# A change to a kernel

A Trainium2 kernel in Tile. Each change is traced through the code before it is run; then its result is given, and at the end why.

## The inputs

From the reference program:

~~~python
kernel_name = 'mk_cond_resid_d1_seqx_r2_c37050'
_drawn_inputs = setup_inputs
def setup_inputs(seed: int=0):
    np.random.seed(seed)
    _w = jnp.asarray
    def _rec_inputs():
        import jax
        import jax.numpy as jnp
        _rk = jax.random.key(seed)
        x = 7.22e-05 + 1 * jax.random.normal(jax.random.fold_in(_rk, 1), (8, 512, 1024), jnp.float32)
        _lenS = 512 - jax.random.randint(jax.random.fold_in(_rk, 7), (8,), 0, max(1, 512 // 4) + 1, jnp.int32)
        _lenS2 = 512 - jax.random.randint(jax.random.fold_in(_rk, 8), (8,), 0, max(1, 512 // 4) + 1, jnp.int32)
        cond_2048 = jax.random.bernoulli(jax.random.fold_in(_rk, 11), 0.5063, (8, 1024)).astype(jnp.float32)
        return (x, cond_2048)
    x, cond_2048 = _rec_inputs()
    def _L0_cond_setup():
        import jax, jax.numpy as jnp
        import numpy as np
        NH = 8
        NEG = -1e+30
        key = jax.random.key(seed)
        k1, k2, k3, k4 = jax.random.split(key, 4)
        B, D, T = (4, 512, 1024)
        x = jax.random.normal(k1, (B, D, T), dtype=jnp.float32)
        mask = jax.random.randint(k2, (B, T), 0, 2).astype(jnp.float32)
        lim = float(np.sqrt(6.0 / (D + D)))
        Wq = jax.random.uniform(k3, (D, D), dtype=jnp.float32, minval=-lim, maxval=lim)
        Wo = jax.random.uniform(k4, (D, D), dtype=jnp.float32, minval=-lim, maxval=lim)
        return {'x': x, 'mask': mask, 'Wq': Wq, 'Wo': Wo}
    _L0_cond_all = _L0_cond_setup()
    _L0_cond_in = {k: v for k, v in _L0_cond_all.items() if k in ('Wq', 'Wo')}
    del _L0_cond_all
    return {'x': x, 'cond_2048': cond_2048, 'L0_cond_Wq': _L0_cond_in['Wq'], 'L0_cond_Wo': _L0_cond_in['Wo']}
def setup_inputs(seed=0):
    import zlib
    import numpy as np
    out = dict(_drawn_inputs(seed))
    spreads = {}
    factors = {}
    for name, (base, spread) in spreads.items():
        noise = np.random.default_rng([zlib.crc32(name.encode()), seed]).standard_normal(out[name].shape)
        drawn = base * np.exp(spread * noise) if base else spread * noise
        out[name] = jnp.asarray(drawn.astype(out[name].dtype))
    for name, factor in factors.items():
        out[name] = (out[name] * factor).astype(out[name].dtype)
    return out
~~~

## The kernel

This version passes the check below. Parts that the changes do not touch are left out, as marked.

~~~python
import math
from collections import defaultdict, deque
from contextlib import ExitStack
import concourse.bass as bass
import concourse.tile as tile
from concourse import mybir
from concourse.masks import make_identity
from concourse._compat import with_exitstack
F32 = mybir.dt.float32
I32 = mybir.dt.int32
AF = mybir.ActivationFunctionType
ALU = mybir.AluOpType
AX = mybir.AxisListType
PSUM = bass.MemoryType.PSUM
DRAM = bass.MemoryType.DRAM
NH = 8
NEG = -1e30
BIG = 3.0e38
Q = 32
SHORT = 536
LONG = 576
TINY = 1e-26
@with_exitstack
def attention_of_all_tokens(ctx, tc, x, mask, out, ident, wqT, woT):
    nc = tc.nc
    B, D, T = x.shape
    P = 128
    DK = D // NH
    SCALE = 1.0 / math.sqrt(DK)
    ND = D // P
    NT = T // P
    NB = 512
    NN = T // NB
    G = NB // P
    A = P // Q
    sb = ctx.enter_context(tc.tile_pool(name="gsb", bufs=2))
    ps = ctx.enter_context(tc.tile_pool(name="gps", bufs=2, space=PSUM))
    dr = ctx.enter_context(tc.tile_pool(name="gdr", bufs=2, space=DRAM))
    def bank(name):
        return ps.tile([P, NB], F32, tag="t", name=name, bufs=4)
    xs, cqs, ncs, npens = {}, {}, {}, {}
    def load_batch(b):
        xs[b] = []
        for c in range(ND):
            xt = sb.tile([P, T], F32, tag="x", name=f"x_{b}_{c}", bufs=ND)
            nc.sync.dma_start(xt, x[b, c * P : (c + 1) * P, :])
            xs[b].append(xt)
    def load_mask(b):
        cq = sb.tile([P, NT], F32, tag="cq", name=f"cq_{b}")
        with nc.allow_non_contiguous_dma(reason="a column of the mask"):
            nc.sync.dma_start(cq, mask[b].rearrange("(t p) -> p t", p=P))
        n = sb.tile([P, NB], F32, tag="nc", name=f"nc_{b}")
# ... lines 53 to 58 left out
        npen = sb.tile([P, T], F32, tag="npen", name=f"npen_{b}")
# ... lines 60 to 63 left out
    def prep_tasks(b, pr):
        nm = f"{b}_{pr}"
        qT = sb.tile([P, T], F32, tag="qT", name=f"qT_{nm}", bufs=1)
        def project(n):
# ... lines 68 to 80 left out
            for h in range(2):
                rows = slice(h * DK, (h + 1) * DK)
                q2 = sb.tile([P, T], F32, tag="q2", name=f"q2_{nm}_{h}", bufs=3)
# ... lines 84 to 86 left out
                k2 = sb.tile([P, NB], F32, tag="k2", name=f"k2_{nm}_{h}", bufs=3)
                nc.gpsimd.tensor_tensor(k2, q2[:, 0:NB], ncs[b], ALU.mult)
                q2s[b, pr, h], k2s[b, pr, h] = q2, k2
        def values():
            v = sb.tile([P, T], F32, tag="v", name=f"v_{nm}", bufs=1)
            nc.vector.transpose(
                v.rearrange("p (j b) -> p b j", j=Q), qT.rearrange("p (b j) -> p b j", j=Q)
            )
            vds[b, pr] = dr.tile([P, T], F32, tag="vd", name=f"vd_{nm}", bufs=3)
            nc.sync.dma_start(vds[b, pr], v)
        return [lambda n=n: project(n) for n in range(NN)] + [values]
    vds = {}
    def spread(b, pr, h):
        if (b, pr) not in vds:
            return
        v4 = sb.tile([P, DK, T // Q], F32, tag="v4", name=f"v4_{b}_{pr}_{h}", bufs=2)
        for a in range(A):
            nc.sync.dma_start(
                v4[a * Q : (a + 1) * Q, :, :].rearrange("i (d j) b -> i d (j b)", d=2),
                vds[b, pr][h * DK : (h + 1) * DK, :].rearrange("(d i) n -> i d n", i=Q),
            )
        v4s[b, pr, h] = v4
    es, rs, sums, ris, tes, rbs, cTs, avs = {}, {}, {}, {}, {}, {}, {}, {}
    def scores(u):
# ... lines 111 to 113 left out
        s = ps.tile([P, T], F32, tag="s", name=f"s_{nm}")
# ... lines 115 to 123 left out
        if c == 0:
            sums[b, pr, h] = sb.tile([P, NT], F32, tag="sum", name=f"sum_{nm}")
            rs[b, pr, h] = sb.tile([P, T // Q, NT, Q], F32, tag="r", name=f"r_{nm}")
        e = sb.tile([P, T], F32, tag="e", name=f"e_{nm}", bufs=3)
        least = sb.tile([P, 1], F32, tag="least", name=f"least_{nm}", bufs=4)
# ... lines 129 to 134 left out
        es[u] = e
    def turn(u):
        b, pr, h, c = u
        nc.vector.transpose(
            rs[b, pr, h][:, :, c, :], es.pop(u).rearrange("p (b j) -> p b j", j=Q)
        )
    def invert(head):
        ris[head] = sb.tile([P, NT], F32, tag="ri", name="ri_%d_%d_%d" % head)
        nc.vector.reciprocal(ris[head], sums.pop(head))
    def shares(head):
# ... lines 145 to 149 left out
        rt = sb.tile([NT, P], F32, tag="rt", name=f"rt_{nm}")
        nc.scalar.copy(rt, pt[:NT, :P])
        row = dr.tile([NT, P], F32, tag="row", name=f"row_{nm}")
        nc.sync.dma_start(row, rt)
        if h == 0:
            rbs[b, pr] = sb.tile([P, T], F32, tag="rb", name=f"rb_{nm}", bufs=1)
# ... lines 156 to 159 left out
    def attend(head, part):
# ... lines 161 to 180 left out
        if h == 0:
            tes[b, pr] = [
                sb.tile([P, NT, A, Q], F32, tag=f"te{m}", name=f"te{m}_{nm}", bufs=1)
                for m in range(2)
            ]
            cTs[b, pr] = [
                sb.tile([P, NB], F32, tag="cT", name=f"cT_{nm}_{n}", bufs=10) for n in range(NN)
# ... lines 188 to 207 left out
    def output(b, ec, n):
        nm = f"{b}_{ec}_{n}"
        cols = slice(n * NB, (n + 1) * NB)
        xr = sb.tile([P, NB], F32, tag="xr", name=f"xr_{nm}")
        nc.sync.dma_start(xr, x[b, ec * P : (ec + 1) * P, cols])
        po = bank(f"po_{nm}")
# ... lines 214 to 221 left out
        o = sb.tile([P, NB], F32, tag="o", name=f"o_{nm}")
# ... lines 223 to 270 left out
def attention_of_kept_tokens(ctx, tc, x, mask, wq, wo, out, ident, wqT, woT, verdict, flag):
    nc = tc.nc
    B, D, T = x.shape
    P = 128
    DK = D // NH
    SCALE = 1.0 / math.sqrt(DK)
    ND = D // P
    NT = T // P
    NB = 512
    NN = T // NB
    G = NB // P
    A = P // Q
    NQ = 4
    NC = -(-LONG // P)
    LAST = NC - 1
    LP = LAST * P
    W = NC * P
    assert LP < SHORT < LONG == LP + DK and DK == P // 2
    NK = KH = END = 0
    sizes, places = [], []
    heads = [slice(h * DK, (h + 1) * DK) for h in range(2)]
    def fit_to(n):
        nonlocal NK, KH, END
        NK, KH, END = n, n // 2, n - LP
        assert max(Q, END) in (Q, DK)
        sizes[:] = [P] * LAST + [END]
        places[:] = [slice(END + c * P, END + (c + 1) * P) for c in range(LAST)] + [slice(0, END)]
    sb = ctx.enter_context(tc.tile_pool(name="fsb", bufs=2))
    ps = ctx.enter_context(tc.tile_pool(name="fps", bufs=2, space=PSUM))
    dr = ctx.enter_context(tc.tile_pool(name="fdr", bufs=2, space=DRAM))
    keep = ctx.enter_context(tc.tile_pool(name="keep", bufs=1))
    quadrant = keep.tile([P, A], F32, name="quadrant")
    within = keep.tile([P, Q], F32, name="within")
    key = keep.tile([P, NC], F32, name="key")
    kept = keep.tile([P, B], F32, name="kept")
    origin = keep.tile([P, B, NT], I32, name="origin")
    placed = keep.tile([P, B, NT], F32, name="placed")
    block_origin = keep.tile([P, NT], I32, name="block_origin")
    pads = keep.tile([P, B, NC], F32, name="pads")
    pens = keep.tile([P, B, NC], F32, name="pens")
    blanks = keep.tile([P, B, NC], F32, name="blanks")
    low = keep.tile([P, 2, LAST], F32, name="low")
    lowest = keep.tile([P, DK], F32, name="lowest")
    sums = [keep.tile([P, 2, NC], F32, name=f"sums_{i}") for i in range(2)]
    ris = [keep.tile([P, Q], F32, name=f"ris_{i}") for i in range(2)]
    homes = [keep.tile([B * NT, P], F32, name=f"home_{i}") for i in range(2)]
    seen = {}
    ranks = dr.tile([B * NT, P], F32, name="ranks", bufs=1)
    rows_of_x = [dr.tile([T + 1, D], F32, name=f"xd_{b}", bufs=1) for b in range(B)]
    def bank(name, tag="t"):
        return ps.tile([P, NB], F32, tag=tag, name=name, bufs=2)
# ... lines 322 to 324 left out
    def load_piece(b, r, d, queue=None):
        if r == 0 and d == 0:
            xs[b] = []
        if d == 0:
            xs[b].append(sb.tile([P, ND, NB], F32, tag="x", name=f"x_{b}_{r}", bufs=NN))
        rows = x[b, d * P : (d + 1) * P, r * NB : (r + 1) * NB]
        (queue or nc.sync).dma_start(xs[b][r][:, d, :], rows)
    def turn_first(i):
        n = T // NQ
        if i == 0:
            seen["xt"] = sb.tile([P, D // Q, T // A], F32, tag="whole", name="xt_0", bufs=1)
        xt = seen["xt"].rearrange("p k n -> p (k n)").rearrange("p (k c) -> p k c", c=P)
        xt = xt[:, i * n // Q : (i + 1) * n // Q, :]
        r, at = divmod(i * n, NB)
# ... lines 339 to 342 left out
        for a in range(A):
            rows = rows_of_x[0][:T, a * P : (a + 1) * P]
            to = rows.rearrange("(a k t) c -> a t k c", a=A, t=Q)[i]
            (nc.sync, nc.gpsimd)[a % 2].dma_start(to, xt[a * Q : (a + 1) * Q, :, :])
    def turn(b, i):
        n = T // NQ
        r, at = divmod(i * n, NB)
        xt = sb.tile([P, n // Q, P], F32, tag="xt", name=f"xt_{b}_{i}", bufs=2)
# ... lines 351 to 354 left out
        def store():
            for a in range(A):
                rows = rows_of_x[b][:T, a * P : (a + 1) * P]
                if b < B - 1:
                    to = rows.rearrange("(k a t) c -> a t k c", a=A, t=Q)[i]
                else:
                    to = rows.rearrange("(a k t) c -> a t k c", a=A, t=Q)[i]
                nc.sync.dma_start(to, xt[a * Q : (a + 1) * Q, :, :])
        stores[1].append(store)
    def end_rows(b, queue=None):
        (queue or nc.gpsimd).dma_start(
            rows_of_x[b][T, :].rearrange("(a f) -> a f", a=Q), seen["zero"]
        )
    def add_features(b, i):
        r, d = divmod(i, ND)
        if i == 0:
            xbars[b] = (sb if b else keep).tile([P, ND, NN], F32, tag=f"xbar_{min(b, 1)}", name=f"xbar_{b}")
        junk = sb.tile([P, NB], F32, tag="junka", name=f"junka_{b}_{i}", bufs=1)
        nc.scalar.activation(junk, xs[b][r][:, d, :], AF.Copy, accum_out=xbars[b][:, d, r : r + 1])
    def mean_of(b):
        total = sb.tile([P, ND], F32, tag="total", name=f"total_{b}")
        nc.vector.tensor_tensor(total, xbars[b][:, :, 0], xbars[b][:, :, 1], ALU.add)
        xmeans[b] = sb.tile([P, ND, A], F32, tag="mean", name=f"mean_{b}")
        nc.vector.tensor_tensor(
            xmeans[b],
            total.unsqueeze(2).to_broadcast([P, ND, A]),
            quadrant.unsqueeze(1).to_broadcast([P, ND, A]),
            ALU.mult,
        )
    def place_ranks(b):
        rank = sb.tile([P, T], F32, tag="rank", name=f"rank_{b}", bufs=1)
        found = sb.tile([P, NC], F32, tag="found", name=f"found_{b}")
        if b:
            source = sb.tile([P, NC], I32, tag="source", name=f"source_{b}")
        else:
            source = keep.tile([P, NC], I32, name="source_0")
        searches[b] = rank, found, source
    def load_ranks(b, queue=None):
        place_ranks(b)
        (queue or nc.sync).dma_start(
            searches[b][0],
            ranks[b * NT : (b + 1) * NT, :].rearrange("c p -> (c p)").partition_broadcast(P),
        )
    def search(b, i):
        rank, found, source = searches[b]
        junk = sb.tile([P, T], F32, tag="junk", name=f"junk_{b}_{i}", bufs=1)
        col = slice(i, i + 1)
        n = T - i * P
        nc.vector.tensor_scalar(
            junk[:, :n], rank[:, i * P :], key[:, col], 0.0, ALU.is_le, ALU.add, accum_out=found[:, col]
        )
        nc.vector.tensor_scalar(source[:, col], found[:, col], float(i * P), None, ALU.add)
    def gather(b, i):
        n = sizes[i]
        if i == 0:
            xins[b] = []
        xin = sb.tile([P, D], F32, tag="xin", name=f"xin_{b}_{i}", bufs=NC)
        nc.gpsimd.indirect_dma_start(
            out=xin[:n, :],
            out_offset=None,
            in_=rows_of_x[b],
            in_offset=bass.IndirectOffsetOnAxis(ap=searches[b][2][:n, i : i + 1], axis=0),
        )
        xins[b].append(xin)
    def collect(b, i, tag="t", copy=None):
        n = sizes[i]
        xin = xins[b][i]
        pt = bank(f"xc_{b}_{i}", tag)
        for d in range(ND):
            nc.tensor.transpose(
                pt[:, d * n : (d + 1) * n], xin[:n, d * P : (d + 1) * P], ident[:n, :n]
            )
        (copy or nc.vector.tensor_copy)(
            xcs[b][:, :, i * P : i * P + n],
            pt[:, : ND * n].rearrange("p (d n) -> p d n", d=ND),
        )
    def put_mean(b):
        xcs[b] = sb.tile([P, ND, NK + 1], F32, tag="xc", name=f"xc_{b}", bufs=2)
        pm = bank(f"mean_{b}")
        for d in range(ND):
            nc.tensor.matmul(
                pm[d * Q : (d + 1) * Q, :A], within, xmeans[b][:, d, :], start=True, stop=True
            )
        nc.vector.tensor_scalar(xcs[b][:, :, NK], pm[:, :A], 1.0 / T, None, ALU.mult)
    qTs, qms, vs, tops, biases, shares = {}, {}, {}, {}, {}, {}
    pqs = {}
    def place_queries(pair, tag="t"):
        b, pr = pair
        span = max(Q, END)
        n = NK + -(-(W - NK) // span) * span
        qTs[pair] = sb.tile([P, n], F32, tag="qT", name=f"qT_{b}_{pr}", bufs=2)
        pqs[pair] = [bank(f"pq_{b}_{pr}_{hf}", tag) for hf in range(2)]
# ... lines 447 to 460 left out
    def project(pair, cross, tag="t"):
        b, pr = pair
        if not cross:
            place_queries(pair, tag)
        for d in range(ND):
            for r in range(2):
                rows = slice(r * DK, (r + 1) * DK)
                hf = r ^ cross
                n = KH + hf
# ... lines 470 to 482 left out
    def take_queries(pair):
# ... lines 484 to 493 left out
        qms[pair] = sb.tile([P, 1], F32, tag="qm", name=f"qm_{b}_{pr}", bufs=4)
        nc.vector.tensor_copy(qms[pair], hi[:, KH : KH + 1])
    def turn_values(pair):
        nm = "%d_%d" % pair
        qT = qTs[pair]
        v = vs[pair] = sb.tile([P, NC, P], F32, tag="v", name=f"v_{nm}", bufs=2)
# ... lines 500 to 518 left out
    def square(pair):
        sq = sb.tile([P, NC, P], F32, tag="sq", name="sq_%d_%d" % pair, bufs=1)
        nc.scalar.activation(sq, vs[pair], AF.Square)
        return sq
    def top_of(pair, sq):
        nm = "%d_%d" % pair
        lengths = sb.tile([P, 2 * NC], F32, tag="len", name=f"len_{nm}")
        nc.vector.tensor_reduce(
            lengths,
            sq.rearrange("p c (h d) -> p (c h) d", h=2),
            axis=AX.X,
            op=ALU.add,
        )
        tops[pair] = sb.tile([P, 1], F32, tag="top", name=f"top_{nm}")
        nc.vector.tensor_reduce(tops[pair], lengths, axis=AX.X, op=ALU.max)
    def bias_of(pair):
# ... lines 535 to 548 left out
        m = sb.tile([P, 3], F32, tag="m", name=f"m_{nm}")
# ... lines 550 to 553 left out
        biases[pair] = sb.tile([P, NC], F32, tag="bias", name=f"bias_{nm}")
        nc.vector.tensor_scalar(biases[pair], pens[:, b, :], m, None, ALU.add)
    def blank_share(pair):
        b, pr = pair
        nm = f"{b}_{pr}"
        share = sb.tile([P, NC], F32, tag="share", name=f"share_{nm}")
        nc.scalar.activation(share, biases[pair], AF.Exp)
        nc.vector.tensor_tensor(share, share, blanks[:, b, :], ALU.mult)
        nc.vector.tensor_tensor(share, pads[:, b, :], share, ALU.subtract)
        shares[pair] = share
    es, rbs, cTs, avs, begun = {}, {}, {}, {}, set()
    halves, mixes, sides, joined = {}, {}, {}, {}
    reader, gate = [None, None], [None]
    behind = mybir.DependencyInfo(mybir.DependencyClass.Sync, mybir.DependencyReason.DATA)
    def note(read):
        reader[0] = reader[0] or read.ins.name
    def open_slot():
        gate[0] = reader[0] or reader[1]
        reader[0] = None
    def pass_gate(mm):
        if gate[0]:
            tc.add_manual_dep(mm.ins, gate[0], behind, reason="other row tiles' banks")
            gate[0] = None
    def scores(pair, c):
        qT, nm = qTs[pair], "%d_%d_%d" % (*pair, c)
        acc = sums[pair[1] % 2]
        if c < LAST:
            e = sb.tile([P, 2, 2, KH], F32, tag="e", name=f"e_{nm}", bufs=4)
            s = [ps.tile([P, 2, NB], F32, tag="s", name=f"s_{nm}_{h}") for h in range(2)]
# ... lines 583 to 595 left out
        else:
            e = sb.tile([P, 2, KH], F32, tag="el", name=f"el_{nm}")
            s = ps.tile([P, 2, NB], F32, tag="s", name=f"s_{nm}")
# ... lines 599 to 639 left out
    def weigh_behind(pair, before, c):
        cross = c in (2, 4)
        if c == 0:
            if before:
                weigh(before, LAST - 1, cross)
                weigh(before, LAST, cross)
            return
        if c > 1:
            weigh(pair, c - 2, cross)
        weigh(pair, c - 1, cross)
    def place_contexts(pair):
        b, pr = pair
        half = (b, pr // 2)
        if pr % 2 == 0:
            n = LP + max(Q, END)
            halves[half] = sb.tile([P, 2, n], F32, tag="cT", name="cT_%d_%d" % half, bufs=ND)
        cTs[pair] = halves[half][:, pr % 2, :]
        return cTs[pair]
    def end_values(pair):
        cT = place_contexts(pair)
        for hf, av in enumerate(avs.pop(pair)):
            read = nc.scalar.copy(cT[:, hf * KH : (hf + 1) * KH], av[:, :KH])
        note(read)
    def end_values_last(pair):
        cT = place_contexts(pair)
        for hf, av in enumerate(avs.pop(pair)):
            if hf:
                sum_last(pair)
            cols = slice(hf * KH, (hf + 1) * KH)
            nc.vector.tensor_tensor(cT[:, cols], av[:, :KH], rbs[pair][:, cols], ALU.mult)
        mean_last(pair)
    def mean_last(pair):
        cT = cTs[pair]
        n = cT.shape[1] - NK + 1
        nc.vector.tensor_copy(cT[:, NK - 1 :], qms.pop(pair).to_broadcast([P, n]))
    def spread(pair, inv):
        rb = rbs[pair] = sb.tile([P, W], F32, tag="rb", name="rb_%d_%d" % pair)
        for at, n in ((0, LAST), (LAST, 1)):
# ... lines 678 to 688 left out
    def inverses(pair):
        b, pr = pair
        acc, ri = sums[pr % 2], ris[pr % 2]
        nc.vector.tensor_tensor(
            acc, acc, shares.pop(pair).unsqueeze(1).to_broadcast([P, 2, NC]), ALU.add
        )
        nc.vector.tensor_tensor(low, low, acc[:, :, :LAST], ALU.min)
        nc.vector.tensor_scalar(acc[:, :, :LAST], acc[:, :, :LAST], TINY, None, ALU.max)
        inv = ri[:, : 2 * NC].rearrange("p (h c) -> p h c", h=2)
        nc.vector.reciprocal(inv[:, :, :LAST], acc[:, :, :LAST])
        nc.vector.tensor_copy(inv[:, :, LAST], acc[:, :, LAST])
        return inv
    def invert(pair):
        b, pr = pair
        inverses(pair)
        ri = ris[pr % 2]
        rt = sb.tile([P, Q], F32, tag="rt", name=f"rt_{b}_{pr}")
        nc.vector.transpose(rt, ri)
        row = dr.tile([2, NC, A, Q], F32, tag="row", name=f"row_{b}_{pr}")
        for a in range(A):
            nc.gpsimd.dma_start(
                row[:, :, a, :].rearrange("h c j -> (h c) j"), rt[a * Q : a * Q + 2 * NC, :]
            )
        inverted[pair] = row
    def load_inverses(pair):
        b, pr = pair
        row = inverted.pop(pair)
        rb = sb.tile([P, W], F32, tag="rb", name=f"rb_{b}_{pr}")
        for h in range(2):
            nc.sync.dma_start(
                rb[h * DK : (h + 1) * DK, :],
                row[h].rearrange("c a j -> (c a j)").partition_broadcast(DK),
            )
        rbs[pair] = rb
    def sum_last(pair):
        rb = rbs[pair]
        end = rb[:, LP : LP + DK]
        nc.vector.tensor_tensor(end, end, rb[:, LP + DK : W], ALU.add)
        nc.vector.tensor_tensor(lowest, lowest, end, ALU.min)
        nc.vector.tensor_scalar(end, end, TINY, None, ALU.max)
        nc.vector.reciprocal(end, end)
    def contexts(pair):
        sum_last(pair)
        cT, rb = cTs[pair], rbs.pop(pair)
        nc.vector.tensor_tensor(cT[:, :NK], cT[:, :NK], rb[:, :NK], ALU.mult)
        mean_last(pair)
    ods, gs, wholes, pos, inverted = {}, {}, {}, {}, {}
    def place_outputs(b):
        if b not in ods:
            ods[b] = dr.tile([NK, D], F32, tag="od", name=f"od_{b}")
        return ods[b]
    def output(b, i, k=0, of=1):
# ... lines 741 to 743 left out
        if k == 0:
            pos[b, i] = sb.tile([P, D], F32, tag="oc", name=f"oc_{b}_{i}", bufs=ND)
        oc = pos[b, i]
        cols = slice(k * w // of, (k + 1) * w // of)
        po = bank(f"po_{b}_{i}_{k}")
        for pr in range(ND):
            for j in range(parts):
                nc.tensor.matmul(
                    po[j * n : (j + 1) * n, cols],
                    cTs[b, pr][:, i * P : i * P + n],
                    woT[:, pr, j * w + cols.start : j * w + cols.stop],
                    start=(pr == 0),
                    stop=(pr == ND - 1),
                )
        note(nc.scalar.copy(oc[:, cols], po[:, cols]))
        if k + 1 < of:
            return
        od = place_outputs(b)
        for j in range(parts):
            nc.gpsimd.dma_start(od[places[i], j * w : (j + 1) * w], oc[j * n : j * n + sizes[i], :w])
    def mix_weights(k):
        m = 2 * P
        at = lambda i, j: woT[:, 2 * i : 2 * i + 2, j * m : (j + 1) * m]
        mix = [weights["mix"][:, d, :].rearrange("p (k e) -> p k e", k=2) for d in range(ND)]
        a, c = ((at(0, 1), at(0, 0)), (at(1, 1), mix[0]), (at(1, 1), at(0, 1)), (at(1, 0), mix[1]))[k]
        nc.vector.tensor_tensor(mix[k], a, c, ALU.subtract)
    def quarter(b, i, j):
        return halves[b, j][:, :, i * 2 * P : (i + 1) * 2 * P]
    def mix_contexts(b, k):
        if k == 3:
            mixes[b, 3] = mixes[b, 1]
        else:
            mixes[b, k] = sb.tile([P, 2, 2 * P], F32, tag="mix", name=f"mix_{b}_{k}")
        op = ALU.add if k == 0 else ALU.subtract
        a, c = (
            lambda: (quarter(b, 1, 0), quarter(b, 1, 1)),
# ... lines 780 to 784 left out
    def half_product(b, k):
        m = 2 * P
        mix = [weights["mix"][:, d, :].rearrange("p (k e) -> p k e", k=2) for d in range(ND)]
        at = lambda i, j: woT[:, 2 * i : 2 * i + 2, j * m : (j + 1) * m]
# ... lines 789 to 797 left out
        right = (at(0, 0), at(1, 0), at(1, 1), mix[3], mix[0], mix[1], mix[2])[k - 1]
        po = bank(f"ph_{b}_{k}")
        for t in range(2):
            for i in range(2):
                nc.tensor.matmul(
                    po[:, t * m : (t + 1) * m],
                    left[:, i, t * P : (t + 1) * P],
                    right[:, i, :],
# ... lines 806 to 808 left out
        if k == 1:
            sides[b, 1] = sb.tile([P, D], F32, tag="oc", name=f"side_{b}_1", bufs=ND)
            note(nc.scalar.copy(sides[b, 1], po))
            return
        po = po.rearrange("p (t e) -> p t e", t=2)
        side = lambda j: sides[b, j].rearrange("p (t e) -> p t e", t=2)
        if k in (5, 6):
            sides[b, k] = sb.tile([P, D], F32, tag="oc", name=f"side_{b}_{k}", bufs=ND)
            note(nc.vector.tensor_tensor(side(k), po, side({6: 1, 5: 6}[k]), ALU.add))
            return
        row, col, other = {2: (0, 0, 1), 7: (1, 1, 5), 4: (1, 0, 6), 3: (0, 1, 5)}[k]
        if k in (2, 7):
            joined[b, row] = sb.tile([P, 2, D], F32, tag="joined", name=f"joined_{b}_{row}")
        to = joined[b, row]
        note(
            nc.vector.tensor_tensor(to[:, :, col * m : (col + 1) * m], po, side(other), ALU.add)
        )
        if k == 7:
            nc.vector.tensor_tensor(side(6), po, side(6), ALU.add)
        if k in (3, 4):
            od = place_outputs(b)
            first = places[2 * row].start
            nc.gpsimd.dma_start(
                od[first : first + m, :].rearrange("(t p) e -> p t e", p=P), to
            )
    partials = {}
    def plain(pr):
        return woT[:, pr, :].rearrange("p (a d f) -> p d a f", a=A, d=ND)
    def last_products(b, i, prs, po):
        n = max(Q, sizes[i])
        for pr in prs:
            first, last = pr == prs[0], pr == prs[-1]
            if i < LAST:
                to = po.rearrange("p (d a f) -> p d a f", a=A, d=ND)
                nc.tensor.matmul(
                    to, cTs[b, pr][:, i * P : i * P + n], plain(pr), start=first, stop=last
                )
                continue
            w = D * n // P
            for j in range(P // n):
                nc.tensor.matmul(
                    po[j * n : (j + 1) * n, :w].rearrange("p (d a f) -> p d a f", a=A, f=Q),
                    cTs[b, pr][:, i * P : i * P + n],
                    plain(pr)[:, j * (w // P) : (j + 1) * (w // P)],
# ... lines 853 to 855 left out
    def width(i):
        return D * max(Q, sizes[i]) // P
    def begin_output(b, i):
        po = bank(f"pa_{b}_{i}")
        last_products(b, i, range(ND - 1), po)
        pa = sb.tile([P, D], F32, tag="xin", name=f"pa_{b}_{i}", bufs=NC)
        note(nc.scalar.copy(pa[:, : width(i)], po[:, : width(i)]))
        partials[i] = pa
    def end_output(b, i, tag):
        n, w = max(Q, sizes[i]), width(i)
        od = place_outputs(b)
        po = bank(f"po_{b}_{i}", tag)
        last_products(b, i, [ND - 1], po)
        tag = "oc" if i < LAST else "short"
        oc = sb.tile([P, w], F32, tag=tag, name=f"oc_{b}_{i}", bufs=ND if i < LAST else 1)
        nc.vector.tensor_tensor(oc[:, :w], po[:, :w], partials[i][:, :w], ALU.add)
        if i < LAST:
            nc.sync.dma_start(od[places[i], :], oc)
# ... lines 874 to 878 left out
    def place_blocks():
        for a in range(A):
            for j in range(A):
                nc.gpsimd.tensor_copy(
                    block_origin[a * Q : (a + 1) * Q, j::A],
                    placed[j * Q : (j + 1) * Q, 0, a * (NT // A) : (a + 1) * (NT // A)],
                )
    def in_blocks(t):
        return t.rearrange("(k f) (a n) -> a f k n", f=Q, a=A)
    def load_rows(b, i):
        g = sb.tile([P, D], F32, tag="g", name=f"g_{b}_{i}", bufs=NT)
        if b:
            nc.sync.dma_start(g, rows_of_x[b][i * P : (i + 1) * P, :])
        else:
            rows = rows_of_x[b][:T, :].rearrange("(a n) c -> a n c", a=A)
            for a in range(A):
                nc.sync.dma_start(g[a * Q : (a + 1) * Q, :], rows[a, i * Q : (i + 1) * Q, :])
        gs[b, i] = g
    def finish_blocks(b, i):
        if i == 0:
            wholes[b] = sb.tile([P, D // Q, T // A], F32, tag="whole", name=f"whole_{b}", bufs=1)
        whole = wholes[b]
# ... lines 901 to 907 left out
            def store(a):
                nc.sync.dma_start(
                    in_blocks(out[b])[a][:, :, cols], whole[a * Q : (a + 1) * Q, :, cols]
                )
            stores[0].extend(lambda a=a: store(a) for a in range(A))
    def fetch_last(b):
        for i in range(NT):
            tag, bufs = ("xin", NC) if i < NC else ("g", NT)
            g = sb.tile([P, D], F32, tag=tag, name=f"g_{b}_{i}", bufs=bufs)
            rows = min(NK, END + (i + 1) * P)
            nc.gpsimd.indirect_dma_start(
                out=g,
                out_offset=None,
                in_=ods[b][0:rows, :],
                in_offset=bass.IndirectOffsetOnAxis(ap=origin[:, b, i : i + 1], axis=0),
            )
            gs[b, i] = g
    def fetch(b, i):
        nc.gpsimd.indirect_dma_start(
            out=gs[b, i],
            out_offset=None,
            in_=ods[b],
            in_offset=bass.IndirectOffsetOnAxis(
                ap=origin[:, b, i : i + 1] if b else block_origin[:, i : i + 1], axis=0
            ),
            compute_op=ALU.add,
        )
    def finish_tokens(b, i):
        r, at = divmod(i * P, NB)
        xr = xs[b][r][:, :, at : at + P]
        pt = bank(f"o_{b}_{i}", ("t", "av")[i % 2])
        for d in range(ND):
            cols = slice(d * P, (d + 1) * P)
            nc.tensor.transpose(pt[:, cols], gs[b, i][:, cols], ident)
        nc.vector.tensor_tensor(xr, pt.rearrange("p (d t) -> p d t", d=ND), xr, ALU.add)
        nc.scalar.dma_start(
            out[b, :, i * P : (i + 1) * P].rearrange("(d p) t -> p d t", d=ND), xr
        )
    def issue_stores(n=1):
        for store in stores[1]:
            store()
        stores[1] = stores[0][:n]
        stores[0] = stores[0][n:]
    pairs = [(b, pr) for b in range(B) for pr in range(ND)]
    def load_weights(w, nm, queue=None):
        ws = []
        for e in range(ND):
            t = sb.tile([P, D], F32, tag="g", name=f"{nm}_{e}", bufs=NT)
            (queue or nc.sync).dma_start(t, w[e * P : (e + 1) * P, :])
            ws.append(t)
        return ws
    def load_outputs():
        t = weights["mix"] = weights.get("mix") or keep.tile([P, ND, D], F32, name="wo")
        for e in range(ND):
            nc.sync.dma_start(t[:, e, :], wo[e * P : (e + 1) * P, :])
        return [t[:, e, :] for e in range(ND)]
# ... lines 964 to 976 left out
    def turn_outputs(d, tag):
        pt = bank(f"wo_t{d}", tag)
        for e in range(ND):
            nc.tensor.transpose(
                pt[:, e * P : (e + 1) * P], weights["wo"][e][:, d * P : (d + 1) * P], ident
            )
        nc.scalar.copy(
            woT[:, d, :].rearrange("p (a d f) -> p a d f", a=A, d=ND),
            pt.rearrange("p (d a f) -> p a d f", a=A, d=ND),
        )
    def early():
        BC = B * NT
        mrow = keep.tile([BC, P], F32, name="mrow")
# ... lines 990 to 994 left out
        seen["zero"] = keep.tile([Q, D // Q], F32, name="zero")
# ... lines 996 to 998 left out
        ones = keep.tile([P, P], F32, name="ones")
        nc.gpsimd.memset(ones, 1.0)
        upto = keep.tile([P, P], F32, name="upto")
        before = keep.tile([BC, B, NT], F32, name="before")
        same = keep.tile([BC, B], F32, name="same")
        def where(t, src, pattern, op, base, mult):
            nc.gpsimd.affine_select(
                t, src, pattern=pattern, compare_op=op, fill=0.0, base=base, channel_multiplier=mult
            )
# ... lines 1008 to 1023 left out
        totals = keep.tile([BC, 2], F32, name="totals")
        spread = keep.tile([BC, 2, P], F32, name="spread")
        odd = keep.tile([BC, P], F32, name="odd")
# ... lines 1027 to 1033 left out
        mcol = keep.tile([P, BC], F32, name="mcol")
# ... lines 1035 to 1043 left out
        rank = keep.tile([BC, P], F32, name="rank_row")
        nc.scalar.copy(rank, pr[:BC, :P])
        nc.vector.tensor_copy(kept, pk[:, 0:B])
        most = keep.tile([P, 2], F32, name="most")
# ... lines 1048 to 1081 left out
    def load_mixed():
        BC = B * NT
        mids = slice(NT, (B - 1) * NT)
        by_rows = mask.rearrange("b (c p) -> b c p", p=P)
        by_blocks = mask[1 : B - 1].rearrange("b (a c q) -> a b c q", a=A, q=Q)
        mixed = seen["mixed"] = keep.tile([BC, P], F32, tag="mixed", name="mixed")
        nc.sync.dma_start(mixed[:NT, :], by_rows[0])
        nc.sync.dma_start(mixed[(B - 1) * NT :, :], by_rows[B - 1])
        for a in range(A):
            nc.sync.dma_start(mixed[mids, a * Q : (a + 1) * Q], by_blocks[a])
    def turn_mixed():
        BC = B * NT
        mixed, totals, spread, mcol = (seen[k] for k in ("mixed", "totals", "spread", "mcol"))
        pt = bank("mixed_t")
        nc.tensor.transpose(pt[:, :BC], mixed, ident[:BC, :BC])
        nc.scalar.copy(mcol, pt[:, :BC])
        nc.vector.tensor_reduce(totals[:, 0:1], mixed, axis=AX.X, op=ALU.add)
        nc.vector.tensor_copy(spread[:, 0, :], totals[:, 0:1].to_broadcast([BC, P]))
    def rank_mixed():
        BC = B * NT
# ... lines 1102 to 1110 left out
        rank = seen["rank"] = keep.tile([BC, P], F32, tag="mixed_rank", name="mixed_rank")
        note(nc.scalar.copy(rank, pr[:BC, :P]))
        nc.sync.dma_start(ranks, rank)
    def count_blanks():
# ... lines 1115 to 1123 left out
        nc.vector.tensor_scalar(
            blanks[DK:P, :, LAST], blanks[DK:P, :, LAST], float(KH), None, ALU.min
        )
    def place_all():
        BC = B * NT
        mrow, rank = seen["mixed"], seen["rank"]
        home, wrap = homes
        nc.vector.tensor_scalar(home, rank, float(-NK), None, ALU.add)
        nc.vector.tensor_tensor(home, home, mrow, ALU.mult)
        nc.vector.tensor_scalar(home, home, float(NK - 1 + END), None, ALU.add)
        nc.vector.tensor_scalar(wrap, home, float(NK), float(-NK), ALU.is_ge, ALU.mult)
        nc.vector.tensor_tensor(home, home, wrap, ALU.add)
    def turn_places():
        BC = B * NT
        pt = bank("home_t")
        nc.tensor.transpose(pt[:, :BC], homes[0], ident[:BC, :BC])
        nc.vector.tensor_copy(placed, pt[:, :BC].rearrange("p (b c) -> p b c", c=NT))
        nc.vector.tensor_copy(origin, placed)
    def plan():
        todo = defaultdict(list)
        held = {}
        def put(b, pr, c, task, *args, rank=0):
            todo[b, pr, c].append((rank, task, args))
        def squares(pair):
            held[pair] = square(pair)
        def bias_and_share(pair):
            bias_of(pair)
            blank_share(pair)
# ... lines 1152 to 1159 left out
        for n in range(1, B):
            if n == 1:
                turns = [(0, 0, 0), (0, 0, 1), (0, 0, 3), (0, 0, 4)]
                finds = [(0, 1, 0), (0, 1, 3), (0, 1, 3), (0, 1, 4), (0, 2, 0)]
                feats = [None] * (ND + 2) + [(0, 0, 4), (0, 1, 0)]
                takes = finds
                means, mean = (0, 2, 1), (0, 2, 3)
                turned = [(0, 2, 3)] * NC
            else:
                b = n - 2
                if n == 2:
                    loads = [(0, 1, i) for i in range(NC)] + [(0, 2, i) for i in range(3)]
                    turns = [(0, 2, 3), (0, 2, 4), (0, 3, 1), (0, 3, 3)]
                    feats = [(0, 2, 3)] * 2 + [(0, 2, 4)] * 2
                    feats += [(0, 3, 0), (0, 3, 1), (0, 3, 2), (0, 3, 4)]
                else:
                    loads = [(b, 0, i) for i in range(4)]
                    loads += [(b, 1, 0), (b, 1, 2), (b, 1, 4), (b, 2, 0)]
                    turns = [(b, 1, 1), (b, 2, 1), (b, 2, 3), (b, 3, 1)]
                    feats = [(b, 1, 1), (b, 1, 4), (b, 2, 1), (b, 2, 4), (b, 2, 4)]
                    feats += [(b, 3, 1), (b, 3, 4), (b, 3, 4)]
# ... lines 1181 to 1183 left out
                finds = takes = [(b + 1, 0, i) for i in range(NC)]
                means, mean = (b + 1, 0, 1), (b + 1, 0, 3)
                turned = [(b + 1, 1, 3)] * 2 + [(b + 1, 2, 3)] * 2 + [(b + 1, 1, 3)]
            for i in range(NQ):
                put(*turns[i], turn, n, i, rank=7.15 if turns[i][2] == LAST - 1 else 1)
# ... lines 1189 to 1191 left out
            for i in range(NC):
                put(*finds[i], search, n, i)
                put(*takes[i], gather, n, i, rank=2)
                if i in (0, 2):
                    put(*turned[i], collect, n, i, rank=7)
                else:
                    put(*turned[i], collect, n, i, "t", nc.scalar.copy, rank=7.2)
            put(*means, mean_of, n)
            put(*mean, put_mean, n, rank=6.5)
        for b in range(B - 1):
            nxt = b + 1
            steps = ((1, 2), (6, 5), (7, 4, LAST + P), (3,))
            at = [(nxt, 1), (nxt, 2), (nxt, 3), (nxt + 1, 0)]
            if b == B - 3:
                steps = ((1, 2), (6, 5, LAST + P), (7, 3, 4))
            elif b == B - 2:
                steps = ((1, LAST + P, 2, 6, 5, 7, 3, 4),)
            for i, step in enumerate(steps):
                for k in step:
                    task, k = (output, k - P) if k > P else (half_product, k)
                    put(*at[i], 3, task, b, k, rank=7.1)
                    if b == B - 2 and task is half_product and k == 5:
                        for j in (2, 3):
                            put(*at[i], 3, mix_contexts, b, j, rank=7.1)
            if b < B - 2:
                put(nxt, 1, 3, mix_contexts, b, 0, rank=7.4)
                put(nxt, 1, 3, mix_contexts, b, 1, rank=7.4)
                put(nxt, 3, 2, mix_contexts, b, 2, rank=5.5)
                put(nxt, 3, 2, mix_contexts, b, 3, rank=5.5)
            else:
                for k in range(2):
                    put(nxt, 1, 1 + k, mix_contexts, b, k, rank=5.5)
            if b < B - 3:
                after = [(nxt + 1, i // NC, i % NC) for i in range(4 * NC)]
                firsts, slots = after[3:], after[6:]
                ends = [(2, 0), (2, 3), (2, 3), (2, 4), (3, 0), (3, 3), (3, 3), (3, 3)]
                ends = [(nxt + 1, *at) for at in ends]
            elif b == B - 3:
                firsts = [(nxt, 2 + i // NC, i % NC) for i in range(2, 2 + NT)]
                slots = [(nxt, ND - 1, LAST)] * 2 + [(nxt + 1, 0, i // 2) for i in range(NT - 2)]
                ends = [(0, 3), (0, 3), (1, 0), (1, 0), (1, 3), (1, 3), (1, 3), (1, 3)]
                ends = [(nxt + 1, *at) for at in ends]
            else:
                firsts = [(nxt, 1 + i // NC, i % NC) for i in range(NT)]
                slots = [(2, 1), (2, 1), (2, 2), (2, 3), (2, 4), (3, 0), (3, 0), (3, 1)]
                slots = [(nxt, *at) for at in slots]
                ends = [(nxt, 3, c) for c in (0, 0, 3, 3, 3, 3, 3, 3)]
            for i in range(NT):
                put(*firsts[i], load_rows, b, i, rank=1)
                put(*slots[i], fetch, b, i, rank=3)
            for i, at in enumerate(ends):
                put(*at, finish_blocks, b, i, rank=(2, 2, 2, 7.15, 4.5)[at[2]])
# ... lines 1244 to 1246 left out
        for k in range(ND):
            put(0, 3, 2 + k // 2, mix_weights, k, rank=7)
        put(0, 0, 1, turn_mixed, rank=7)
        put(0, 0, 3, rank_mixed, rank=3)
        put(0, 0, 4, load_ranks, 1)
        put(0, 1, 1, place_all, rank=1)
        put(0, 1, 3, turn_places, rank=7)
        for b in range(2, B):
            put(0, 3, b % NC, end_rows, b, rank=2)
        put(0, 2, 2, place_blocks, rank=0)
        return todo
    def late(n):
        fit_to(n)
        ods.clear()
        begun.clear()
        reader[:] = None, None
        mean_of(0)
# ... lines 1264 to 1267 left out
        for r in range(NN):
            for d in range(ND):
                load_piece(1, r, d, nc.gpsimd)
        load_mixed()
        put_mean(0)
# ... lines 1273 to 1275 left out
        for i in range(NC):
            if i < ND - 1:
                turn_outputs(i + 1, "av")
            collect(0, i, "t", nc.scalar.copy if i == LAST else None)
        project_first(pairs[0])
        for i in range(ND):
# ... lines 1282 to 1296 left out
        for p, pair in enumerate(pairs):
            b, pr = pair
            before = pairs[p - 1] if p else None
            final = p + 1 == len(pairs)
            for c in range(NC):
                scores(pair, c)
                open_slot()
                if c == 0 and not final:
                    project(pairs[p + 1], int(p == 0))
                weigh_behind(pair, before, c)
                if c == 0 and before:
                    end_values(before)
                    if final:
                        inv = inverses(before)
                    else:
                        invert(before)
                tasks = sorted(todo[b, pr, c], key=lambda t: t[0])
                for rank, task, args in tasks:
                    if rank < 5:
                        task(*args)
                if final and c == 1:
                    spread(before, inv)
                    contexts(before)
# ... lines 1320 to 1324 left out
                issue_stores(1 + (p >= len(pairs) - ND - 1))
                if before in inverted and c == 2:
                    load_inverses(before)
        while stores[0] or stores[1]:
# ... lines 1329 to 1337 left out
        worst = sb.tile([P, 2], F32, tag="worst", name="worst")
# ... lines 1339 to 1345 left out
        one = sb.tile([1, 1], F32, tag="one", name="one")
# ... lines 1347 to 1354 left out
def turn_all_weights(ctx, tc, weights, ident):
    nc = tc.nc
    P, ND, D = weights[0][1].shape
    sb = ctx.enter_context(tc.tile_pool(name="wsb", bufs=2 * ND))
    ps = ctx.enter_context(tc.tile_pool(name="wps", bufs=2, space=PSUM))
    for k, (w, wT) in enumerate(weights):
        rows = []
        for e in range(ND):
            t = sb.tile([P, D], F32, tag="w", name=f"w_{k}_{e}")
            nc.sync.dma_start(t, w[e * P : (e + 1) * P, :])
            rows.append(t)
        for d in range(ND):
            pt = ps.tile([P, D], F32, tag="wt", name=f"wt_{k}_{d}")
# ... lines 1368 to 1381 left out
):
    nc = tc.nc
    B, D, T = x.shape
    P = 128
    ND = D // P
    const = ctx.enter_context(tc.tile_pool(name="const", bufs=1))
    ident = const.tile([P, P], F32, name="ident")
    wqT = const.tile([P, ND, D], F32, name="wqT")
    woT = const.tile([P, ND, D], F32, name="woT")
    verdict = const.tile([P, 1], I32, name="verdict")
    flag = const.tile([1, 1], I32, name="flag")
# ... lines 1393 to 1410 left out
_INS = ['x', 'cond_2048', 'L0_cond_Wq', 'L0_cond_Wo']
_OUTS = [((8, 512, 1024), 'float32')]
def kernel(**inputs):
# ... lines 1414 to 1420 left out
    for name in _INS:
        a = _np.ascontiguousarray(inputs[name])
        arrays[f"in_{name}_dram"] = a
        args.append(nc.dram_tensor(f"in_{name}_dram", a.shape, _mybir.dt.from_np(a.dtype), kind="ExternalInput").ap())
    for i, (shape, dtype) in enumerate(_OUTS):
        dt = _mybir.dt.from_np(_np.dtype(dtype))
        args.append(nc.dram_tensor(f"out_{i}_dram", shape, dt, kind="ExternalOutput").ap())
# ... lines 1428 to 1433 left out
~~~

## The check

Each version is built for the chip and then run in the instruction-level simulator with its race detector on. The run must end, and the outputs must be finite and agree with the reference within bounds. A version can fail by a data race, a semaphore race, a deadlock, NaN or inf, wrong values, a read of memory that it has not written, or a refusal by the build. The simulator fills memory that was never written with NaN and refuses most reads of bytes that still belong to an earlier tile. Tile gives a tile its slot at its first write; tiles of one tag take their slots in the order in which the code first writes them, while other ready work may be reordered; a deadlock over slots is found when the kernel is built. The race detector takes semaphore waits and drains, with what follows from them, as order. Queue order serves between TensorE's matmuls and transposes, except in the row-tile case below; on another engine it does not order a compute instruction's write after an earlier compute instruction's read, whatever the distance. It also counts as data races, when nothing orders them, two engines on one PSUM bank and 32-partition quadrant, reads included; two matmuls from different row tiles of one tiling mode into one bank and quadrant; and two Pool instructions in which different Q7 cores both read or both write the same 16 partitions, the cores being counted from each operand's start partition. A wait on an engine's compute instruction covers its earlier compute instructions. Most reads of SBUF or PSUM bytes last written under another tensor's name are refused, padding included.

## Change 1, to the kernel above

~~~diff
--- before.py
+++ after.py
@@ -404,6 +404,9 @@
             junk[:, :n], rank[:, i * P :], key[:, col], 0.0, ALU.is_le, ALU.add, accum_out=found[:, col]
         )
         nc.vector.tensor_scalar(source[:, col], found[:, col], float(i * P), None, ALU.add)
+    def wait_for_values(pair):
+        tick = sb.tile([1, 2], F32, tag="tick", name="tick_%d_%d" % pair)
+        nc.gpsimd.tensor_copy(tick, vs[pair][0:1, 0, DK - 1 : DK + 1])
     def gather(b, i):
         n = sizes[i]
         if i == 0:
@@ -816,16 +819,26 @@
             sides[b, k] = sb.tile([P, D], F32, tag="oc", name=f"side_{b}_{k}", bufs=ND)
             note(nc.vector.tensor_tensor(side(k), po, side({6: 1, 5: 6}[k]), ALU.add))
             return
-        row, col, other = {2: (0, 0, 1), 7: (1, 1, 5), 4: (1, 0, 6), 3: (0, 1, 5)}[k]
-        if k in (2, 7):
+        row = int(k in (4, 7))
+        if (b, row) not in joined:
             joined[b, row] = sb.tile([P, 2, D], F32, tag="joined", name=f"joined_{b}_{row}")
         to = joined[b, row]
-        note(
-            nc.vector.tensor_tensor(to[:, :, col * m : (col + 1) * m], po, side(other), ALU.add)
-        )
+        def join(col, other):
+            cols = slice(col * m, (col + 1) * m)
+            note(nc.vector.tensor_tensor(to[:, :, cols], po, side(other), ALU.add))
+        if k in (2, 3):
+            join(k - 2, 1 if k == 2 else 5)
         if k == 7:
+            join(1, 5)
+        if row and (b, 8) in sides:
+            join(0, 6)
+        elif row:
             nc.vector.tensor_tensor(side(6), po, side(6), ALU.add)
-        if k in (3, 4):
+        whole = k == 3 or row and (b, 8) in sides
+        sides[b, 8] = sides.get((b, 8)) or bool(row) or None
+        if sides[b, 8] is None:
+            del sides[b, 8]
+        if whole:
             od = place_outputs(b)
             first = places[2 * row].start
             nc.gpsimd.dma_start(
@@ -1181,11 +1194,13 @@
                 for i in range(NN * A):
                     put(*loads[i], load_piece, n, i // A, i % A)
                 put(b, 2, 0, load_ranks, n)
-                finds = takes = [(b + 1, 0, i) for i in range(NC)]
+                finds = [(b + 1, 0, min(i, 3)) for i in range(NC)]
+                takes = [(b + 1, 0, 0)] + [(b + 1, 0, 3)] * (NC - 1)
+                put(b + 1, 0, 3, wait_for_values, (b + 1, 1), rank=1)
                 means, mean = (b + 1, 0, 1), (b + 1, 0, 3)
                 turned = [(b + 1, 1, 3)] * 2 + [(b + 1, 2, 3)] * 2 + [(b + 1, 1, 3)]
             for i in range(NQ):
-                put(*turns[i], turn, n, i, rank=7.15 if turns[i][2] == LAST - 1 else 1)
+                put(*turns[i], turn, n, i, rank=6.8 if turns[i][2] == LAST - 1 else 1)
             for i in range(NN * ND):
                 if feats[i]:
                     put(*feats[i], add_features, n, i, rank=1)
@@ -1205,7 +1220,7 @@
             if b == B - 3:
                 steps = ((1, 2), (6, 5, LAST + P), (7, 3, 4))
             elif b == B - 2:
-                steps = ((1, LAST + P, 2, 6, 5, 7, 3, 4),)
+                steps = ((1, 2, 6, 5, 4, 7, 3, LAST + P),)
             for i, step in enumerate(steps):
                 for k in step:
                     task, k = (output, k - P) if k > P else (half_product, k)
@@ -1214,8 +1229,8 @@
                         for j in (2, 3):
                             put(*at[i], 3, mix_contexts, b, j, rank=7.1)
             if b < B - 2:
-                put(nxt, 1, 3, mix_contexts, b, 0, rank=7.4)
-                put(nxt, 1, 3, mix_contexts, b, 1, rank=7.4)
+                put(nxt, 1, 3, mix_contexts, b, 0, rank=6.8)
+                put(nxt, 1, 3, mix_contexts, b, 1, rank=6.8)
                 put(nxt, 3, 2, mix_contexts, b, 2, rank=5.5)
                 put(nxt, 3, 2, mix_contexts, b, 3, rank=5.5)
             else:
@@ -1228,8 +1243,8 @@
                 ends = [(nxt + 1, *at) for at in ends]
             elif b == B - 3:
                 firsts = [(nxt, 2 + i // NC, i % NC) for i in range(2, 2 + NT)]
-                slots = [(nxt, ND - 1, LAST)] * 2 + [(nxt + 1, 0, i // 2) for i in range(NT - 2)]
-                ends = [(0, 3), (0, 3), (1, 0), (1, 0), (1, 3), (1, 3), (1, 3), (1, 3)]
+                slots = [(nxt + 1, 0, i // 2) for i in range(NT)]
+                ends = [(1, 0), (1, 0)] + [(1, 3)] * (NT - 2)
                 ends = [(nxt + 1, *at) for at in ends]
             else:
                 firsts = [(nxt, 1 + i // NC, i % NC) for i in range(NT)]
@@ -1240,12 +1255,12 @@
                 put(*firsts[i], load_rows, b, i, rank=1)
                 put(*slots[i], fetch, b, i, rank=3)
             for i, at in enumerate(ends):
-                put(*at, finish_blocks, b, i, rank=(2, 2, 2, 7.15, 4.5)[at[2]])
+                put(*at, finish_blocks, b, i, rank=(2, 2, 2, 6.8, 4.5)[at[2]])
         last = B - 1
         for i in (LAST, 0, 1, 2):
             put(last, 3, 3 + (i == 2), begin_output, last, i, rank=7)
         for k in range(ND):
-            put(0, 3, 2 + k // 2, mix_weights, k, rank=7)
+            put(*((0, 3, 1), (0, 3, 2), (0, 3, 3), (1, 1, 2))[k], mix_weights, k, rank=5.5)
         put(0, 0, 1, turn_mixed, rank=7)
         put(0, 0, 3, rank_mixed, rank=3)
         put(0, 0, 4, load_ranks, 1)
@@ -1259,6 +1274,8 @@
         fit_to(n)
         ods.clear()
         begun.clear()
+        sides.clear()
+        joined.clear()
         reader[:] = None, None
         mean_of(0)
         for i in range(NC):
~~~

### Trace

1. The diff in order.
 - New `wait_for_values`: a Pool `tensor_copy` of `vs[pair][0:1, 0, 63:65]` into a [1, 2] tile, new tag `tick`, two slots.
 - `half_product`: the join of rows no longer fixes whether k=7 or k=4 is first. A marker `sides[b, 8]` is added. Tags `joined` and `oc` are involved.
 - `finds`/`takes` for n >= 2: search at c = 0, 1, 2, 3, 3, gather at c = 0, 3, 3, 3, 3, and the tick at (n-1, 0, 3).
 - `turn` and `finish_blocks` at c=3: rank 7.15 becomes 6.8.
 - `steps` for b = B-2: order 1, 2, 6, 5, 4, 7, 3, then `output` of LAST.
 - `mix_contexts` 0 and 1 for b < B-2: rank 7.4 becomes 6.8.
 - B-3: `fetch` and `finish_blocks` move later.
 - `mix_weights`: new slots, rank 5.5.
 - `late`: clears `sides` and `joined`.

2. The join, usual order (7 then 4). At k=2, row=0, `joined[b,0]` is made and join(0, 1) gives po2+side1. `sides[b,8]` becomes None and is deleted. At k=7, row=1, `joined[b,1]` is made and join(1, 5) runs. The marker is absent, so `side(6)` += po7. `whole` is `k == 3 or row and ...`, which is False. The marker becomes True. At k=4 the marker is present: join(0, 6) gives po4+side6+po7, and `whole` is True. At k=3, row=0, join(1, 5) runs, and `whole` is True for row 0. These are the old formulas, with one store per row.

3. The join at B-2 (4 then 7). k=4 makes the tile, writes nothing to it, and does `side(6)` += po4. k=7 does join(1, 5) = po7+side5, then join(0, 6) = po7+side6+po4, then stores. Is side5 already built from side6 by then? Order 6, 5 puts k=5's `side({6: 1, 5: 6}[k])` before k=4 changes side6. Both columns of `joined[b,1]` are written before the store.

4. Are operands ready when k=4 precedes 7? `right` for k=4 is `mix[3]`, a weight mix made long before. The `left` lines are left out. `mix_contexts` 2 and 3 are put directly after k=5 at equal rank, and `sorted` is stable, so both still precede 4, 7 and 3. Mix 2 reuses a slot of tag `mix` after k=5. Mix 3 overwrites mix 1 in place, after k=6 has been written.

5. Does k=4 at B-2 lose its `note`? `note` keeps only the first reader since `open_slot` (`reader[0] = reader[0] or read.ins.name`). In that slot k=1 notes `scalar.copy` before it, so the gate's choice does not change. The read of po by VectorE is still tracked by Tile for release of the bank.

6. `late` may run for both sizes (the caller is left out). A stale marker or `joined` tile from an earlier call would break the second one. `sides.clear()` and `joined.clear()` remove both, and `joined` entries are recreated by the `not in joined` test. Tag `joined` first writes: row 0 at k=2, row 1 at k=7, two slots. The next batch's k=2 waits on an earlier row's store, already written out. No cycle follows. Tag `oc` at B-2: side 1, side 6, side 5, then `oc` of LAST, four slots.

7. `output` of LAST at B-2 is last at (B-1, 1, 3). `fetch` of B-2 starts at (B-1, 2, 1), so all of `od` is written by then in program order, and Tile tracks the DRAM tile.

8. Searches. For n=2: search 0 at (1,0,0) rank 0, then gather 0 rank 2; searches 1 and 2 at c=1 and 2; searches 3 and 4 at c=3 rank 0, then the tick, then gathers 1..4 rank 2. Each gather reads a `source` column already written. `collect` starts at (1,1,3), after all five. Tag `xin` has five slots, freed by the previous batch's collects up to (0,2,3). The `rank` buffer is reloaded at (n-1, 2, 0) for n+1, after the last search. `place_ranks` gives `source` two slots, enough.

9. The tick. Is `vs[n-1, 1]` defined at (n-1, 0, 3)? It is set in `turn_values`; its `put` is among left-out lines. The pair's bias comes by way of `square` and `top_of` on `vs`, so it must exist before scores of (n-1, 1), at the latest in c=4. Nothing printed fixes whether c=3 rank 1 is later than it. If it came later, the first `late` would stop with a missing key in the build. This stays the open point. The operand itself is legal: Pool reads SBUF and writes SBUF, both from partition 0 on core 0. The two columns lie in chunk 0, a full chunk of `v`. The `v` slot's next writer waits for this Pool read by Tile's release. Pool waits on VectorE here.

10. Ranks. `mix_contexts` 0 and 1 are at (nxt,1,3); 0 reads `halves[b,1]`, whose last pair is scaled in the slots of (nxt,0). Products 6 and 5, their users, are at (nxt,2,3). The previous batch's mix 3 is read by k=3 at (nxt,0,3), earlier. `turn` and `finish_blocks` precede the products; their inputs come from earlier slots, and `turn`'s store still goes to `stores[1]`.

11. B-3 block order. Fetches: (B-1, 0, 0..3), two each, then finishes 0 and 1 at (1,0) and 2..7 at (1,3). Tag `g` has eight slots. `load_rows` of B-2 is at (1,0), (1,1), (1,2), (1,3), (1,4), (2,0) and on. Load 2 at (1,2) needs the slot of B-3's tile 2, whose finish is at (1,3). Can that lock? The finish depends on its own fetch and `whole`, and no use of B-2's `g` comes before (2,1). The DMA is on `nc.sync` and finish 2 is on VectorE, so the waiting DMA does not hold finish 2, which runs first. Load 0 at rank 1 and finish 0 at rank 2 in (1,0) resolve the same way. `whole` gets more slack, since its stores from B-4 drain during (B-1,0).

12. `mix_weights`: k=0 at (0,3,1), k=1 at (0,3,2), after mix 0; k=2 at (0,3,3); k=3 at (1,1,2), after mix 1. First users for b=0: k=6 and k=5 at (1,2,3), k=7 and k=4 at (1,3,3). All precede their use. The mix overwrites the loaded `wo` rows; `turn_outputs` for d=1..3 is in the prologue, d=0 is on a left-out line.

13. Weighing: no printed line gives a race, a cycle or a wrong sum. The riskiest new access is the Pool read of `vs`. The need for the values before the next pair's biases, together with Tile's tracking of the read, supports it, though the exact slot is unseen. The forecast is a pass, with a build refusal over that key, or a slot cycle in `g`, as the remaining risk.

Verdict before the run: it passes the check (chance of passing: 80 in 100).

### Result

The version passed the check. It also gave the right result on a Trainium2 chip.

## Why change 1 passed

A near version deadlocked:

~~~text
DeadlockException: Deadlock detected!
Tile joined_1_0_3095 (needed by I-3096, InstTensorTensor from kernel.py::828) is waiting for a slot of tag 'joined' of pool 'fsb' (bufs=2); all of that tag's slots are held by joined_0_0_2008, joined_0_1_2507.
If the tiles on a line above must be live at the same time, raise bufs= for their tag or give some of them another tag.
  line 1443, in kernel: with _tile.TileContext(nc) as tc:
~~~

From that version to this one:

~~~diff
--- before.py
+++ after.py
@@ -1275,4 +1275,6 @@
         ods.clear()
         begun.clear()
+        sides.clear()
+        joined.clear()
         reader[:] = None, None
         mean_of(0)
~~~

The easiest break is in state that outlives one call of `late`. The new test `if (b, row) not in joined:` makes a tile only once per key, where the old code made a fresh one at every k=2 and k=7. `late(n)` takes the size as an argument and rebuilds `ods` and `begun`, so it is evidently traced more than once; the caller is left out.

Without `joined.clear()`, the second call finds the first call's tiles and keeps reading and writing them. A slot comes free only after all uses of its tile. So `joined_0_0_2008` and `joined_0_1_2507` would stay live into the second call, while the first call's batch 1 asks for `joined_1_0_3095`. The tag has `bufs=2`, both held: this is the message. Which uses hold them the message does not say; the likely ones are the second call's.

`sides.clear()` guards another thing. With a stale `sides[b, 8]`, k=7 of the second call would join and store before k=4 had added its product, giving wrong sums (not run).

The deciding rule, all slots of a tag held by live tiles, comes from the message; the reuse comes from the code.

The trace in hindsight. The forecast was right. Step 6 decided it: it names both clears and the `not in joined` test. Step 6 saw only the second call's harm; the near run shows the build stopping earlier, likely on a tile of the first call.

Step 9's missing key, left open, is settled: `vs` exists at that slot. The run also settles step 11's load 2 at (1,2) ahead of finish 2 at (1,3): no cycle in `g`. Steps 4, 9, 10 and 12 rested partly on left-out lines (`left` operands, producers of `vs`, scaling of the last pair, `turn_outputs` for d=0), and step 6 on the unseen caller.

To carry over. When a change replaces an unconditional tile creation by a create-if-absent test on a dictionary, check that the dictionary is emptied before the code is traced again; a leftover entry keeps the old tile's slot held.
